# A change to a kernel

A Trainium2 kernel in raw Bass. Each change is traced through the code before it is run; then its result is given, and at the end why.

## The inputs

From the reference program:

~~~python
kernel_name = 'mk_seq_postln_d2_jaxref_r8_89d953'
~~~

The reference program's inputs, by name, type and shape:

~~~text
L0_attn_x: float32 [32, 256, 128]
L0_attn_w_qkv: float32 [384, 128]
L0_attn_w_out: float32 [128, 128]
L0_attn_b_out: float32 [128]
L0_ffn_W_fc: float32 [512, 128]
L0_ffn_ln_w: float32 [512]
L0_ffn_ln_b: float32 [512]
L0_ffn_W_proj: float32 [128, 512]
L1_attn_ln_g: float32 [128]
L1_attn_ln_b: float32 [128]
L1_attn_W_kv: float32 [128, 256]
L1_attn_W_x: float32 [16, 16]
L1_attn_W_xa: float32 [16, 16]
L1_attn_W_out: float32 [128, 128]
L1_ffn_w_gate: int32 [384, 128]
L1_ffn_w_up: int32 [384, 128]
L1_ffn_w_down: int32 [128, 384]
~~~

## The kernel

This version passes the check below. Parts that the changes do not touch are left out, as marked.

~~~python
import numpy as np
import concourse.bass as bass
from concourse import mybir
from contextlib import ExitStack
FP32 = mybir.dt.float32
BF16 = mybir.dt.bfloat16
INT32 = mybir.dt.int32
ALU = mybir.AluOpType
ACT = mybir.ActivationFunctionType
AX = mybir.AxisListType
P = 128
D = 128
TOK = 256
TILES = TOK // P
HEADS = 16
HD = D // HEADS
PAIRS = HEADS // 2
# ... lines 18 to 22 left out
RUNS = ((0, 3), (3, 2), (5, 1))
HEAD_ROWS = USED * HD
TILE_ROWS = 64
SLOTS = TILE_ROWS // HD
SHIFT_ROW = HEAD_ROWS
# ... lines 28 to 48 stand in the diff
        self.half, self.odd, self.first = half, odd, first
    def plus(self, k):
        n = self.odd + k
        return Batch(self.half + n // 2 if n // 2 else self.half, n % 2, self.first + k)
    def number(self):
        return self.half * 2 + self.odd if self.odd else self.half * 2
def wait(eng, sem, count):
    if isinstance(count, int) and count <= 0:
        return
    eng.wait_ge(sem, count)
def wait_apart(eng, sem, count):
    if not isinstance(count, int):
        count = eng.to_reg(count)
        eng.wait_ge(sem, 1)
    wait(eng, sem, count)
def wait_for_x(sp, before, writes, b, name="x_ready"):
    if isinstance(b.half, int):
        sp.wait_ge(before.sems[name], (b.number() + 1) * writes)
class Phase:
    def __init__(self, core, name):
        self.n, self.core, self.name = core.n, core, name
# ... lines 70 to 84 left out
    def loop(self, first=FIRST, left=4):
# ... lines 86 to 88 left out
def times(i, k, n):
    if isinstance(i.half, int):
        return max(0, min(n, 2 * i.half + i.odd + k + 1))
    assert i.first + i.odd + k >= 0, "no wait in a loop is for less than one"
    return i.half * 2 + (i.odd + k + 1)
# ... lines 94 to 104 left out
        sb = self.sb
        self.bank = [ctx.enter_context(nc.psum_tensor(f"bank{k}", [P, BANK], FP32)) for k in range(8)]
# ... lines 107 to 110 left out
        self.ident = sb("ident", [P, P])
        self.ident_bf = sb("ident_bf", [P, P], BF16)
# ... lines 113 to 121 left out
        self.cols = sb("cols", [P, 10])
        self.w1_kv = sb("w1_kv", [P, 2, D])
        self.w1_qk = sb("w1_qk", [P, D])
# ... lines 125 to 133 left out
        self.stack = [sb(f"stack{k}", [P, 2, PAIRS, TOK], BF16) for k in range(2)]
        self.k_stack = [t[:, 0, :, :] for t in self.stack]
        self.q_stack = [t[:, 1, :, :] for t in self.stack]
    def sb(self, name, shape, dt=FP32):
        return self.ctx.enter_context(self.nc.sbuf_tensor(name, shape, dt))
    def sem(self, name):
        return self.ctx.enter_context(self.nc.semaphore(name))
def prepare(nc, core, w, scratch, ctx):
    bank = core.bank
    early, late = Phase(core, "early"), Phase(core, "late")
    def sb(name, shape, dt=FP32):
        return ctx.enter_context(nc.sbuf_tensor(name, shape, dt, side="right"))
# ... lines 146 to 179 left out
    scaled_ready = late.sem("scaled_ready")
# ... lines 181 to 199 left out
    def _(sp):
# ... lines 201 to 205 left out
        to = core.x_all[:, :, :, :].rearrange("p b t d -> p (b t) d")
# ... lines 207 to 230 left out
        for stack in core.stack:
# ... lines 232 to 292 left out
        for k, to in enumerate((core.w1_gate, core.w1_up, core.w1_down)):
# ... lines 294 to 346 left out
def attention(nc, core, layer, banks, scratch, ctx, x_dram=None, before=None):
    n = core.n
    first = layer == 0
    sides = 2 if first else 1
    scale = float(1.0 / np.sqrt(np.float32(HD))) if first else 1.0
    half_heads = HEADS // 2
    b = [core.bank[k] for k in banks]
    s1, s2 = (b[0:3], b[3:5]) if first else (b[0:2], b[2:4])
    pv, m0, m1 = (b[5:6], b[6], b[7]) if first else (b[4:7], b[7], b[7])
# ... lines 356 to 358 left out
    slots = Slots(first)
    writes = 10 if first else 2 * len(RUNS)
    reads = 1 if first else 4
    def sb(name, shape, dt=FP32):
        return ctx.enter_context(nc.sbuf_tensor(f"{name}_{layer}", shape, dt))
    phase = Phase(core, f"attn{layer}")
    sem = phase.sem
    x_in = [sb(f"x_in{k}", [P, TILES, D]) for k in range(2)]
    x_t = [sb(f"x_t{k}", [P, TOK]) for k in range(2)]
    turned = sb("turned", [P, sides, 2, TOK]) if first else None
# ... lines 369 to 376 stand in the diff
    stats = sb("stats", [P, TILES, 6])
    moments = sb("moments", [P, TILES, 2])
# ... lines 379 to 387 left out
    else:
        v_in = sb("v_in", [P, TILES, D])
# ... lines 390 to 397 left out
    ones_ready = sem("ones_ready")
    x_loaded = [sem(f"x_loaded{k}") for k in range(2)]
    xt_in_psum = sem("xt_in_psum")
    xt_ready = sem("xt_ready")
    x_v_ready = sem("x_v_ready") if first else None
    qk_in_psum = sem("qk_in_psum")
    qk_taken = sem("qk_taken")
    exact_ready = sem("exact_ready") if first else None
    part0_ready = sem("part0_ready")
    rest_ready = sem("rest_ready")
    part1_ready = sem("part1_ready")
    var_ready = sem("var_ready")
    parts_ready = sem("parts_ready")
    parts_written = sem("parts_written")
    stacked = [sem(f"stacked{k}") for k in range(2)]
    v_in_psum = sem("v_in_psum")
    v_taken = sem("v_taken")
    values_ready = None if first else sem("values_ready")
    max_in_psum = sem("max_in_psum")
    max_done = sem("max_done")
    shifts_in_psum = sem("shifts_in_psum")
    shift_rows_ready = sem("shift_rows_ready")
    shifted = [sem(f"shifted{k}") for k in range(2)]
# ... lines 421 to 424 left out
    pv_taken = sem("pv_taken")
    scaled_ready = None if first else sem("scaled_ready")
# ... lines 427 to 429 left out
    o_ready = sem("o_ready")
    ot_in_psum = sem("ot_in_psum")
    ot_ready = sem("ot_ready")
    out_in_psum = sem("out_in_psum")
    added_ready = sem("added_ready") if first else None
    y_ready = sem("y_ready")
# ... lines 436 to 441 left out
    def s1_bank(s):
        return s1[s1_order[s]]
# ... lines 444 to 449 stand in the diff
    def head_before(b, h):
        k = banked.index(h) - len(pv)
        return (b.number() if k >= 0 else b.number() - 1) * half_heads + (banked[k] // 2 + 1), banked[k] % 2
    def stack_rows(parity, rows=HEAD_ROWS):
        return slice(parity * TILE_ROWS, parity * TILE_ROWS + rows)
    @phase.engine("sync")
    def _(sp):
        source = x_dram.rearrange("b (t p) d -> b p t d", p=P) if first else None
        def shift_rows_in(b, hf):
# ... lines 459 to 464 stand in the diff
                src = parts[b.odd][:, k:k + 1, sides - 1, :]
                if m > 1:
                    src = src.broadcast_to([P, m, TOK])
                sp.dma_start(scratch[0, s:s + m, :, :].rearrange("s r n -> r s n"), src).then_inc(parts_written, 16)
                sp.dma_start(scratch[1, s:s + m, :, :].rearrange("s r n -> r s n"),
                             parts[b.odd][:, Q_PART[s]:Q_PART[s] + m, 0, :]).then_inc(parts_written, 16)
        def parts_out_in_stack_order(b):
            for parity in range(2):
                split = parts[b.odd][parity * TILE_ROWS:(parity + 1) * TILE_ROWS, :, :, :]
                for s, m in RUNS[:2]:
                    q = K_PART[s]
                    to = scratch[:, parity, s:s + m, :, :].rearrange("e s r n -> e r s n")
                    sp.dma_start(to[0], split[:, 0:m, 1, :]).then_inc(parts_written, 16)
                    sp.dma_start(to[1], split[:, q:q + 1, 0, :].broadcast_to([TILE_ROWS, m, TOK])).then_inc(parts_written, 16)
                k_and_q = split.rearrange("p k e n -> p (k e) n")[:, 1:5:3, :]
                sp.dma_start(scratch[:, parity, USED - 1, :, :].rearrange("e r n -> r e n"), k_and_q).then_inc(parts_written, 16)
        def stack_in(b, i, on, hf):
            if on(0):
                wait_apart(sp, s_in_psum, i.number() * HEADS + half_heads * (hf + 1))
            prs = slice(4 * hf, 4 * hf + 4)
            if first:
                src = scratch.rearrange("e a s (d r) n -> e (a s d) r n", r=PAIRS)[:, :, prs, :]
                sp.dma_start(core.stack[b.odd][:, :, prs, :].rearrange("p e r n -> p e (r n)"),
                             src.rearrange("e p r n -> p e (r n)")).then_inc(stacked[hf], 16)
                return
            for parity in range(2):
                for side, to in ((0, core.k_stack[b.odd][stack_rows(parity), prs, :]),
                                 (1, core.q_stack[b.odd][stack_rows(parity), prs, :])):
                    src = scratch[side, :, parity * 64:(parity + 1) * 64, :].rearrange(
                        "s (d r) n -> s d r n", r=PAIRS)[:, :, prs, :].rearrange("s d r n -> s d (r n)")
                    sp.dma_start(to.rearrange("q r n -> q (r n)"), src).then_inc(stacked[hf], 16)
        def step(i, on):
            if on(4):
                b = i.plus(4)
                if before:
                    wait_for_x(sp, before, TILES, b, "xh_ready")
# ... lines 501 to 507 stand in the diff
                wait_apart(sp, parts_ready, times(i, 2, n))
# ... lines 509 to 511 left out
                    parts_out_in_stack_order(b)
                else:
# ... lines 514 to 521 stand in the diff
    @phase.engine("gpsimd")
    def _(pool):
        def add_bias(i):
            pool.wait_ge(core.x_all_loaded, 16 * core.x_all_loads)
            wait(pool, y_ready, times(i, -2, n))
# ... lines 527 to 529 left out
        def mix_values(i, t, k):
            if t == 0 and k == 0:
                pool.wait_ge(v_taken, times(i, 1, n))
                wait(pool, pv_done, times(i, -1, n) * HEADS)
            heads = slice(k * half_heads, (k + 1) * half_heads)
            pool.tensor_tensor(values[i.plus(1).odd][:, t, heads, 0:D], core.mix[:, heads, :],
                               v_in[:, t, :].unsqueeze(1).broadcast_to([P, half_heads, D]),
                               op=ALU.mult).then_inc(values_ready, 1)
        def add_odd(b, h):
            pool.wait_ge(scaled_ready, (b.number() * half_heads + (h + 1) // 2) * TILES)
            wait(pool, odd_added, b.number() * (half_heads - 1) + (h - 3) // 2)
# ... lines 541 to 559 left out
        def keep_x_for_v(i):
            b = i.plus(2)
            pool.wait_ge(xt_ready, times(i, 2, n))
            wait(pool, v_in_psum, times(i, 0, n))
            pool.tensor_tensor(x_v[b.odd][:, :], x_t[b.odd][:, :], core.zeros[:, :], op=ALU.add).then_inc(x_v_ready, 1)
        def step0(i, on):
# ... lines 566 to 571 left out
            if on(slots.split):
                split(i.plus(slots.split))
        def step1(i, on):
            for s in range(HEADS):
# ... lines 576 to 579 left out
                if s == 1 and on(-1):
                    add_odd(i.plus(-1), HEADS - 3)
# ... lines 582 to 591 stand in the diff
            zeros = core.zeros[:, :].unsqueeze(1).broadcast_to([P, sides, TOK])
            pool.wait_ge(qk_taken, times(b, 0, n) * sides)
            if not first:
                pool.wait_ge(part0_ready, times(b, 0, n))
                wait(pool, part1_ready, times(b, -1, n))
                pool.tensor_tensor(rest[:, :, :], exact[:, :, :], parts[b.odd][:, 0, :, :], op=ALU.subtract).then_inc(rest_ready, 1)
                return
            pool.tensor_tensor(exact[:, :, :], turned[:, :, 0, :], turned[:, :, 1, :], op=ALU.add).then_inc(exact_ready, 1)
            pool.wait_ge(exact_ready, times(b, 0, n))
            wait(pool, parts_written, times(b, -2, n) * (16 * writes))
            pool.tensor_tensor(parts[b.odd][:, 0, :, :], exact[:, :, :], zeros, op=ALU.add).then_inc(part0_ready, 1)
            pool.wait_ge(part0_ready, times(b, 0, n))
            pool.tensor_tensor(rest[:, :, :], exact[:, :, :], parts[b.odd][:, 0, :, :], op=ALU.subtract).then_inc(rest_ready, 1)
            pool.wait_ge(rest_ready, times(b, 0, n))
            pool.tensor_tensor(parts[b.odd][:, 1, :, :], rest[:, :, :], zeros, op=ALU.add).then_inc(part1_ready, 1)
            pool.wait_ge(part1_ready, times(b, 0, n))
            last_part(b)
        def last_part(b):
            if not first:
                pool.wait_ge(part1_ready, times(b, 0, n))
            pool.tensor_tensor(parts[b.odd][:, 2, :, :], rest[:, :, :], parts[b.odd][:, 1, :, :], op=ALU.subtract).then_inc(parts_ready, 1)
        return step0 if first else step1
    @phase.engine("scalar")
    def _(act):
        def shift_rows_out(b, hf):
# ... lines 617 to 622 stand in the diff
        def scale_head(b, h):
            act.wait_ge(recips_ready, b.number() * HEADS + (h + 1))
            if h > 8:
                wait(act, odd_added, b.number() * (half_heads - 1) + (h - 9) // 2)
            else:
                wait(act, odd_added, b.number() * (half_heads - 1))
            for t in range(TILES):
                to = o_odd[b.odd][:, t, :] if h == 1 else scaled[:, h // 2 % 4, t, :]
                act.activation(to, pv_bank(h)[:, t * (D + 1):t * (D + 1) + D], ACT.Copy,
                               scale=recips[:, h % 2, t:t + 1]).then_inc(scaled_ready, 1)
        def norm(b, ts=range(TILES)):
            act.wait_ge(rstd_ready, b.number() + 1)
            act.wait_ge(norm_shift_ready, b.number() + 1)
            for t in ts:
                act.activation(core.x_all[:, b.number(), t, :], y[:, t, :], ACT.Identity, scale=rstd[:, t:t + 1],
# ... lines 638 to 657 stand in the diff
                if first and s in (slots.norm, slots.norm + 1) and on(-2):
                    norm(i.plus(-2), (s - slots.norm,))
                if first and s == slots.v + 1 and on(1):
# ... lines 661 to 663 left out
                    act.activation(values[b.odd][:, :, :, 0:HD],
                                   m0[:, 0:TOK].rearrange("p (t h d) -> p t h d", t=TILES, d=HD),
                                   ACT.Copy).then_inc(v_taken, 1)
# ... lines 667 to 680 stand in the diff
                    if first:
# ... lines 682 to 688 stand in the diff
                if on(0):
                    act.wait_ge(s_in_psum, i.number() * HEADS + (s + 1))
# ... lines 691 to 694 left out
                    act.activation(probs[:, s % RING, :, :].rearrange("p t n -> p (t n)"), s2[s % 2][:, :], ACT.Exp,
                                   scale=scale).then_inc(exp_done, 1)
# ... lines 697 to 700 left out
    def _(dve):
        def sum_head(b, h):
            dve.wait_ge(recips_ready, b.number() * HEADS + (h + 1))
            wait(dve, pv_taken, (b.number() * half_heads + h // 2) * TILES)
            for t in range(TILES):
                part = pv_bank(h)[:, t * (D + 1):t * (D + 1) + D]
                if h == 0:
                    dve.tensor_scalar(o_even[b.odd][:, t, :], part, recips[:, h % 2, t:t + 1], None,
                                      ALU.mult).then_inc(pv_taken, 1)
# ... lines 710 to 716 left out
        def scale_heads(i, sub):
            dve.wait_ge(recips_ready, times(i, -1, n))
            wait(dve, ot_in_psum, times(i, -2, n))
            to = o[:, :, :].rearrange("p t (r e a d) -> p (t r) e a d", r=regions, e=2, d=HD)
            heads = m1[:, :].rearrange("p (q a e c) -> p q a e c", a=4, e=2, c=VW // 2)
            factors = recips[:, :, sub].rearrange("p (q a) -> p q a", a=4)
            dve.tensor_tensor(to[:, :, sub, :, :], heads[:, :, :, sub, 0:HD],
                              factors.unsqueeze(3).broadcast_to([P, TILES * regions, 4, HD]),
                              op=ALU.mult).then_inc(o_ready, 1)
        def recip_head(b, h):
            dve.wait_ge(pv_done, b.number() * HEADS + (h + 1))
            if h % 2:
                wait(dve, scaled_ready, (b.number() * half_heads + h // 2) * TILES)
            else:
                wait(dve, pv_taken, (b.number() * half_heads + h // 2) * TILES)
            sums = pv_bank(h)[:, 0:TILES * (D + 1)].rearrange("p (t c) -> p t c", t=TILES)[:, :, D]
# ... lines 733 to 741 stand in the diff
                if s == slots.heads and on(-1):
                    recip_heads(i)
                if not first and on(0 if s >= 4 else -1):
                    b, h = (i, s - 4) if s >= 4 else (i.plus(-1), s + HEADS - 4)
# ... lines 746 to 753 stand in the diff
                if first and s in (slots.q, slots.k) and on(3):
                    side = int(s == slots.k)
                    dve.wait_ge(qk_in_psum, times(i, 2, n) * 2 + (side + 1))
                    wait(dve, exact_ready, times(i, 2, n))
                    dve.tensor_tensor(turned[:, side, :, :], (m1, m0)[side][:, :].rearrange("p (v n) -> p v n", v=2),
                                      core.rope[:, :, :], op=ALU.mult).then_inc(qk_taken, 1)
                if s == slots.out and on(-1):
# ... lines 761 to 765 left out
                    dve.tensor_tensor(y[:, :, :], m1[:, 0:TOK].rearrange("p (t d) -> p t d", t=TILES),
                                      added[:, :, :] if first else core.x_all[:, b.number(), :, :],
                                      op=ALU.add).then_inc(y_ready, 1)
                if s == (slots.out + 1) % HEADS and on(-slots.stats_lag):
                    k = -slots.stats_lag
                    wait_apart(dve, y_ready, times(i, k, n))
                    for t in range(TILES):
                        dve.bn_stats(stats[:, t, :], y[:, t, :]).then_inc(stats_ready, 1)
                if s == (slots.out + 2) % HEADS and on(-slots.factor_lag):
                    k = -slots.factor_lag
                    wait_apart(dve, var_ready, times(i, k - 1, n))
                    wait_apart(dve, minus_mean_ready, times(i, k - 1, n))
                    wait_apart(dve, stats_ready, times(i, k, n) * TILES)
# ... lines 779 to 785 stand in the diff
            else:
                dve.memset(v[:, :, :, D:D + 1], 1.0).then_inc(ones_ready, 1)
        if first:
            for k, v in enumerate(values):
                dve.wait_ge(ones_ready, k + 1)
                dve.memset(v[:, :, :, HD:HD + 1], 1.0).then_inc(ones_ready, 1)
        return step
    @phase.engine("tensor")
    def _(pe):
        def shifts_turned(b, hf):
# ... lines 796 to 803 stand in the diff
            if t == 0:
                if g == 0:
                    pe.wait_ge(v_taken, b.number() + 1)
                pe.wait_ge(exp_done, b.number() * HEADS + 4 * (g + 1))
                if sub == 0:
                    wait(pe, pv_taken, b.number() * regions + r)
# ... lines 810 to 818 left out
        def half_of_products(b, h, half, k):
            q, t = k // TILES, k % TILES
            rows = slice(half * TILE_ROWS, (half + 1) * TILE_ROWS)
            return pe.matmul(pv_bank(h)[:, q * (D + 1):(q + 1) * (D + 1)], probs[rows, h % RING, t, q * P:(q + 1) * P],
                             values[b.odd][rows, t, h, :], start=(half == 0 and k == 0),
                             stop=(half == 1 and t == TILES - 1), skip_group_check=True)
        def lower_product(b, h, k):
            if k == 0:
                if h == 0:
# ... lines 828 to 835 stand in the diff
                    wait(pe, scaled_ready if odd else pv_taken, count * TILES)
            product = half_of_products(b, h, 0, k)
            if k == TILES * TILES - 1:
                product.then_inc(half_done, 1)
        def upper_product(b, h, k):
            if k == 0:
                pe.wait_ge(half_done, b.number() * HEADS + (h + 1))
            product = half_of_products(b, h, 1, k)
            if k == TILES * TILES - 1:
# ... lines 845 to 852 stand in the diff
                              core.q_stack[b.odd][rows, s // 2, :], start=True, stop=True)
            if t == TILES - 1:
                score.then_inc(s_in_psum, 1)
        def first_score(b, s, t):
            if t == 0:
                if s % half_heads == 0:
                    pe.wait_ge(stacked[s // half_heads], b.number() * (16 * reads) + 16 * reads)
                wait(pe, max_done, s1_free(b, s))
            h = s ^ 1
            rows = stack_rows(h % 2)
            score = pe.matmul(s1_bank(s)[:, t * TOK:(t + 1) * TOK], core.q_stack[b.odd][rows, h // 2, t * P:(t + 1) * P],
                              core.k_stack[b.odd][rows, h // 2, :], start=True, stop=True)
            if t == TILES - 1:
                score.then_inc(max_in_psum, 1)
        def both_scores(i, on, s):
            for t in range(TILES):
                if on(0):
                    second_score(i, s, t)
                if on(1):
                    first_score(i.plus(1), s, t)
        def rows_together(i, on, s):
            def lower(k):
                if on(0 if s >= 2 else -1):
                    lower_product(i if s >= 2 else i.plus(-1), (s - 2) % HEADS, k)
# ... lines 877 to 888 stand in the diff
            for k in range(TILES * TILES):
                lower(k)
                upper(k)
        def others_of_first(i, on, s):
            if s == slots.shifts1 and on(0):
                wait(pe, xt_ready, times(i, 3, n))
                shifts_turned(i, 1)
            if s in (slots.q, slots.k) and on(3):
                b = i.plus(3)
                side = int(s == slots.k)
                if side == 0:
                    pe.wait_ge(xt_ready, times(i, 3, n))
                    wait(pe, y_ready, times(i, -2, n))
                else:
                    wait(pe, shift_rows_ready, times(i, 0, n) * 2)
                    wait(pe, xt_ready, times(i, 3, n))
# ... lines 905 to 907 left out
                last.then_inc(qk_in_psum, 1)
# ... lines 909 to 927 left out
            if s == slots.ot and on(-1):
# ... lines 929 to 931 left out
                last.then_inc(ot_in_psum, 1)
            if s == slots.shifts0 and on(1):
                wait(pe, o_ready, times(i, -1, n) * 2)
                wait(pe, qk_taken, times(i, 3, n) * 2 - 1)
                shifts_turned(i.plus(1), 0)
            if s == slots.xt and on(slots.xt_ahead):
                b = i.plus(slots.xt_ahead)
                pe.wait_ge(x_loaded[b.odd], (b.half + 1) * 16)
                wait(pe, v_taken, times(i, 0, n))
                wait(pe, qk_taken, times(i, 2, n) * 2)
                for t in range(TILES):
                    last = pe.transpose(m0[:, t * P:(t + 1) * P], x_in[b.odd][:, t, :], core.ident[:, :])
                last.then_inc(xt_in_psum, 1)
            if s == slots.out and on(-1):
                pe.wait_ge(ot_ready, times(i, -1, n))
                if on(1):
                    pe.wait_ge(shift_rows_ready, i.plus(1).number() * 2 + 1)
                for t in range(TILES):
                    last = pe.matmul(m1[:, t * P:(t + 1) * P], o_t[:, t * P:(t + 1) * P], core.w0_out[:, :],
# ... lines 951 to 1008 stand in the diff
                    others_of_first(i, on, s)
                else:
# ... lines 1011 to 1021 left out
def ffn0(nc, core, before, ctx):
# ... lines 1023 to 1029 left out
    def sb(name, shape, dt=FP32):
        return ctx.enter_context(nc.sbuf_tensor(f"{name}_f0", shape, dt, side="right"))
    phase = Phase(core, "ffn0")
    sem = phase.sem
    x_in = [sb(f"x_in{k}", [P, TILES, D]) for k in range(2)]
    x_t = [sb(f"x_t{k}", [P, TOK]) for k in range(2)]
# ... lines 1036 to 1050 left out
    x_loaded = [sem(f"x_loaded{k}") for k in range(2)]
    xt_in_psum = sem("xt_in_psum")
    xt_ready = sem("xt_ready")
# ... lines 1054 to 1063 left out
    y_ready = sem("y_ready")
# ... lines 1065 to 1108 left out
    def _(act):
        def step(i, on):
# ... lines 1111 to 1130 left out
            if on(-2):
                b = i.plus(-2)
                act.wait_ge(norm_shift_ready, times(i, -2, n))
                for t in range(TILES):
                    act.activation(core.xh_all[:, b.number(), t, :], y[b.odd][:, t, :], ACT.Identity,
                                   scale=y_rstd[b.odd][:, 1, t:t + 1], bias=norm_shift[b.odd][:, t:t + 1]).then_inc(xh_ready, 1)
# ... lines 1137 to 1228 left out
def ffn1(nc, core, out, before, ctx):
# ... lines 1230 to 1234 left out
    def sb(name, shape, dt=FP32):
        return ctx.enter_context(nc.sbuf_tensor(f"{name}_f1", shape, dt, side="right"))
    phase = Phase(core, "ffn1")
    sem = phase.sem
    x_in = [sb(f"x_in{k}", [P, TILES, D]) for k in range(2)]
    x_t = [sb(f"x_t{k}", [P, TOK]) for k in range(2)]
# ... lines 1241 to 1248 left out
    x_loaded = [sem(f"x_loaded{k}") for k in range(2)]
    xt_in_psum = sem("xt_in_psum")
    xt_ready = sem("xt_ready")
# ... lines 1252 to 1255 left out
    y_ready = sem("y_ready")
# ... lines 1257 to 1361 left out
def program(core, kind, eng, phases):
    early, late, attn0, ffn0_, attn1, ffn1_ = phases
    n = core.n
    assert n % 2 == 0 and n >= 12
    def final(on_kind, phase, **counts):
        if kind == on_kind:
            for name, count in counts.items():
                eng.wait_ge(phase.sems[name], count)
# ... lines 1370 to 1402 left out
    attn1.begin(kind, eng)
    attn1.at(-4, -3)
    ffn0_.at(n - 8)
    if kind == "sync":
        ffn0_.at(n - 7, n - 6, n - 5)
        final("sync", attn0, s_in_psum=n * HEADS, stacked0=n * 16, stacked1=n * 16)
        attn1.at(-2)
    else:
        attn1.at(-2)
        ffn0_.at(n - 7, n - 6, n - 5)
    ffn0_.at(n - 4, n - 3, n - 2, n - 1)
    final("tensor", ffn0_, h_ready=n * 2)
# ... lines 1415 to 1421 stand in the diff
    attn1.loop()
    attn1.at(n - 4, n - 3, n - 2)
    ffn1_.begin(kind, eng)
    final("tensor", attn1, max_done=n * HEADS)
    ffn1_.at(-3, -2)
    attn1.at(n - 1)
    final("tensor", attn1, exp_done=n * HEADS)
    ffn1_.at(-1)
    attn1.at(n)
    final("tensor", attn1, pv_taken=n * HEADS, scaled_ready=n * HEADS, y_ready=n, shift_rows_ready=2 * n)
    final("vector", attn1, x_ready=n * TILES)
    ffn1_.at(0, 1)
    final("sync", attn1, x_ready=n * TILES)
    ffn1_.loop()
    ffn1_.at(n - 4, n - 3, n - 2, n - 1, n)
    final("sync", ffn1_, stored0=n // 2 * 16, stored1=n // 2 * 16)
def build(nc, x, weights, out):
    n = x.shape[0]
    in_stack_order = nc.dram_tensor("score_parts0", (2, 2, SLOTS, TILE_ROWS, TOK), BF16, kind="Internal").ap()
    by_slot = nc.dram_tensor("score_parts1", (2, USED, P, TOK), BF16, kind="Internal").ap()
    w = dict(weights, x=x)
    w["rope"] = nc.inline_tensor(rope_tables(), name="rope_tables").ap()
    with ExitStack() as ctx:
        core = Core(nc, ctx, n)
# ... lines 1446 to 1451 left out
        attn1 = attention(nc, core, 1, (2, 3, 5, 0, 7, 1, 4, 6), by_slot, places[3], before=ffn0_)
# ... lines 1453 to 1489 left out
~~~

## The check

Each version is built for the chip and then run in the instruction-level simulator with its race detector on. The run must end, and the outputs must be finite and agree with the reference within bounds. A version can fail by a data race, a semaphore race, a deadlock, NaN or inf, wrong values, a read of memory that it has not written, or a refusal by the build. The simulator fills memory that was never written with NaN and refuses most reads of bytes that still belong to an earlier tile.

## Change 1, to the kernel above

~~~diff
--- before.py
+++ after.py
@@ -28,21 +28,22 @@
 RING = 8
 VW = 32
 BESIDE = 2
+LEAD = 4
 SHIFTS_AT = 2 * TOK
 class Slots:
     def __init__(self, first):
-        self.shifts1 = 2 if first else 1
-        self.shifts0 = 10 if first else 9
+        self.shifts1 = 2 if first else None
+        self.shifts0 = 10 if first else 13
         self.v, self.v_ahead = (12, 1) if first else (13, 2)
-        self.xt, self.xt_ahead = (0, 3) if first else (13, 3)
-        self.q, self.q_ahead = (4, 3) if first else (1, 2)
+        self.xt, self.xt_ahead = (0, 3) if first else (8, 3)
+        self.q, self.q_ahead = (4, 3) if first else (11, 3)
         self.k = 6 if first else None
         self.heads = 8 if first else None
-        self.ot = 10 if first else 9
+        self.ot = 10 if first else 8
         self.out = 14 if first else 11
         self.norm, self.norm_lag = (5, 2) if first else (15, 1)
         self.stats_lag, self.factor_lag = (1, 2) if first else (1, 1)
-        self.split = 3 if first else 2
+        self.split = 3
 FIRST = 2
 class Batch:
     def __init__(self, half, odd, first=FIRST):
@@ -369,8 +370,12 @@
     exact = sb("exact", [P, sides, TOK])
     rest = sb("rest", [P, sides, TOK])
     parts = [sb(f"parts{k}", [P, 3, sides, TOK], BF16) for k in range(2)]
-    shifts = sb("shifts", [P, TILES, 2, half_heads if first else P], BF16)
-    shift_rows = [sb(f"shift_rows{k}", [half_heads, TOK], BF16) for k in range(2)]
+    if first:
+        shifts = sb("shifts", [P, TILES, 2, half_heads], BF16)
+        shift_rows = [sb(f"shift_rows{k}", [half_heads, TOK], BF16) for k in range(2)]
+    else:
+        shifts = [sb(f"shifts{k}", [P, TILES, P], BF16) for k in range(2)]
+        shift_rows = sb("shift_rows", [HEADS, TOK], BF16)
     probs = sb("probs", [P, RING, TILES, TOK])
     added = sb("added", [P, TILES, D]) if first else None
     y = sb("y", [P, TILES, D])
@@ -444,6 +449,17 @@
     def s1_free(b, s):
         ago = min(k for k in range(1, HEADS + 1) if s1_order[(s - k) % HEADS] == s1_order[s])
         return b.number() * HEADS + (s - ago + 1)
+    def first_scores_at(i, on, s):
+        if first:
+            return [(i.plus(1), s)] if on(1) else []
+        lead_in = isinstance(i.half, int) and i.number() < 0
+        if s < HEADS - LEAD:
+            scores = [(i.plus(1), s + LEAD)] if on(1) else []
+        else:
+            scores = [(i.plus(2), s + LEAD - HEADS)] if on(2) and not (lead_in and i.number() == -2) else []
+        if lead_in and i.number() == -1 and s == 0:
+            scores = [(i.plus(1), k) for k in range(LEAD)] + scores
+        return scores
     banked = [h for h in range(HEADS) if h != BESIDE]
     def pv_bank(h):
         return m0 if h == BESIDE else pv[banked.index(h) % len(pv)]
@@ -459,6 +475,10 @@
             wait_apart(sp, shift_rows_ready, b.number() * 2 + (hf + 1))
             rows = core.stack[b.odd][SHIFT_ROW:SHIFT_ROW + TILE_ROWS + 1:TILE_ROWS, 1, 4 * hf:4 * hf + 4, :]
             sp.dma_start(rows.rearrange("q r n -> q (r n)"), shift_rows[hf][:, :]).then_inc(shifted[hf], 16)
+        def all_shift_rows_in(b):
+            wait_apart(sp, shift_rows_ready, b.number() + 1)
+            rows = core.stack[b.odd][SHIFT_ROW:SHIFT_ROW + TILE_ROWS + 1:TILE_ROWS, 1, :, :]
+            sp.dma_start(rows.rearrange("q r n -> q (r n)"), shift_rows[:, :]).then_inc(shifted[0], 16)
         def parts_out(b):
             for s, m in RUNS:
                 k = K_PART[s]
@@ -501,7 +521,7 @@
                 wait_apart(sp, xt_in_psum, times(i, 2, n))
                 src = source[b.number(), :, :, :] if first else core.xh_all[:, b.number(), :, :]
                 sp.dma_start(x_in[b.odd][:, :, :], src).then_inc(x_loaded[b.odd], 16)
-            if on(0):
+            if first and on(0):
                 shift_rows_in(i, 1)
             if on(2):
                 b = i.plus(2)
@@ -514,8 +534,10 @@
                     parts_out(b)
                 wait_apart(sp, parts_written, times(i, 2, n) * (16 * writes))
                 stack_in(b, i, on, 0)
-            if on(1):
+            if first and on(1):
                 shift_rows_in(i.plus(1), 0)
+            if not first and on(1):
+                all_shift_rows_in(i.plus(1))
             if on(2):
                 stack_in(i.plus(2), i, on, 1)
         return step
@@ -582,10 +604,10 @@
                 if s == 3 and on(-1):
                     add_odd(i.plus(-1), HEADS - 1)
                     add_both(i.plus(-1))
-                if s == 2 and on(slots.split):
+                if s == 13 and on(slots.split):
                     split(i.plus(slots.split))
-                if s == 5 and on(slots.split):
-                    last_part(i.plus(slots.split))
+                if s == 1 and on(slots.split - 1):
+                    last_part(i.plus(slots.split - 1))
                 if s in (4, 6, 8, 10) and on(1):
                     mix_values(i, (s - 4) // 4, s // 2 % 2)
         def split(b):
@@ -617,6 +639,11 @@
             act.wait_ge(shifts_in_psum, b.number() * 2 + (hf + 1))
             wait(act, shifted[hf], b.number() * 16)
             act.activation(shift_rows[hf][:, :], (m1, m0)[hf][:, :].bitcast(BF16)[0:half_heads, SHIFTS_AT:SHIFTS_AT + TOK], ACT.Copy).then_inc(shift_rows_ready, 1)
+        def all_shift_rows_out(b):
+            act.wait_ge(shifts_in_psum, b.number() + 1)
+            wait(act, shifted[0], b.number() * 16)
+            act.activation(shift_rows[:, :], m0[:, :].bitcast(BF16)[0:HEADS, SHIFTS_AT:SHIFTS_AT + TOK],
+                           ACT.Copy).then_inc(shift_rows_ready, 1)
         def take_heads(b, r):
             act.wait_ge(pv_done, b.number() * groups + 2 * (r + 1))
             act.activation(heads_t[b.odd][:, r, :], pv[0][:, 0:TOK], ACT.Copy).then_inc(pv_taken, 1)
@@ -638,20 +665,25 @@
                                bias=norm_shift[:, t:t + 1]).then_inc(x_ready, 1)
         def take_qk(b):
             act.wait_ge(qk_in_psum, times(b, 0, n))
+            wait(act, y_ready, times(b, -4, n))
             wait(act, rest_ready, times(b, -1, n))
-            act.activation(exact[:, 0, :], m1[:, 0:TOK], ACT.Copy).then_inc(qk_taken, 1)
-            wait(act, parts_written, times(b, -1, n) * (16 * writes))
-            act.activation(parts[b.odd][:, 0, 0, :], m1[:, 0:TOK], ACT.Copy).then_inc(part0_ready, 1)
+            act.activation(exact[:, 0, :], m1[:, TOK:2 * TOK], ACT.Copy).then_inc(qk_taken, 1)
+        def first_part(b):
+            wait(act, parts_written, times(b, -2, n) * (16 * writes))
+            act.wait_ge(qk_taken, times(b, 0, n))
+            act.activation(parts[b.odd][:, 0, 0, :], exact[:, 0, :], ACT.Copy).then_inc(part0_ready, 1)
         def second_part(b):
             act.wait_ge(rest_ready, times(b, 0, n))
             act.activation(parts[b.odd][:, 1, 0, :], rest[:, 0, :], ACT.Copy).then_inc(part1_ready, 1)
         def step(i, on):
             for s in range(HEADS):
-                if not first and s == slots.q and on(slots.q_ahead):
+                if not first and s == slots.q + 1 and on(slots.q_ahead):
                     take_qk(i.plus(slots.q_ahead))
-                if not first and s == 4 and on(slots.q_ahead):
-                    second_part(i.plus(slots.q_ahead))
-                if s == slots.shifts1 and on(0):
+                if not first and s == slots.q + 2 and on(slots.q_ahead):
+                    first_part(i.plus(slots.q_ahead))
+                if not first and s == 0 and on(slots.q_ahead - 1):
+                    second_part(i.plus(slots.q_ahead - 1))
+                if first and s == slots.shifts1 and on(0):
                     shift_rows_out(i, 1)
                 if s == 4 and first and on(-1):
                     take_heads(i.plus(-1), 1)
@@ -667,14 +699,16 @@
                 if not first and s == 15 and on(slots.v_ahead):
                     act.wait_ge(v_in_psum, times(i, slots.v_ahead, n))
                     wait(act, values_ready, times(i, 1, n) * (2 * TILES))
-                    act.activation(v_in[:, :, :].rearrange("p t d -> p (t d)"), m0[:, TOK:2 * TOK], ACT.Copy).then_inc(v_taken, 1)
+                    act.activation(v_in[:, :, :].rearrange("p t d -> p (t d)"), m0[:, 0:TOK], ACT.Copy).then_inc(v_taken, 1)
                 if s == 12 and first and on(0):
                     take_heads(i, 0)
                 if s == slots.ot + (1 if first else 0) and on(-1):
                     act.wait_ge(ot_in_psum, times(i, -1, n))
                     act.activation(o_t[:, :], m1[:, 0:TOK], ACT.Copy).then_inc(ot_ready, 1)
-                if s == slots.shifts0 and on(1):
+                if first and s == slots.shifts0 and on(1):
                     shift_rows_out(i.plus(1), 0)
+                if not first and s == slots.shifts0 and on(1):
+                    all_shift_rows_out(i.plus(1))
                 if s == slots.xt + (1 if first else 0) and on(slots.xt_ahead):
                     b = i.plus(slots.xt_ahead)
                     act.wait_ge(xt_in_psum, times(i, slots.xt_ahead, n))
@@ -682,7 +716,7 @@
                         wait(act, x_v_ready, times(i, 1, n))
                         act.activation(x_t[b.odd][:, :], m0[:, 0:TOK], ACT.Copy).then_inc(xt_ready, 1)
                     else:
-                        act.activation(x_t[b.odd][:, :], m1[:, 0:TOK], ACT.Identity, scale=core.cols[:, 8:9],
+                        act.activation(x_t[b.odd][:, :], m1[:, TOK:2 * TOK], ACT.Identity, scale=core.cols[:, 8:9],
                                        bias=core.cols[:, 9:10]).then_inc(xt_ready, 1)
                 if not first and s % 2 and on(0 if s > 4 else -1):
                     scale_head(i if s > 4 else i.plus(-1), (s - 4) % HEADS)
@@ -733,9 +767,12 @@
             dve.reciprocal(recips[:, h % 2, :], sums).then_inc(recips_ready, 1)
         def max_of_head(b, s):
             h = s ^ 1
-            hf, col = h // half_heads, h % 2 * 4 + h // 2 % 4
+            if first:
+                to = shifts[:, :, h // half_heads, h % 2 * 4 + h // 2 % 4]
+            else:
+                to = shifts[b.odd][:, :, h % 2 * PAIRS + h // 2]
             dve.wait_ge(max_in_psum, b.number() * HEADS + (s + 1))
-            dve.tensor_reduce(shifts[:, :, hf, col], s1_bank(s)[:, :].rearrange("p (t n) -> p t n", t=TILES),
+            dve.tensor_reduce(to, s1_bank(s)[:, :].rearrange("p (t n) -> p t n", t=TILES),
                               op=ALU.max, axis=AX.X, negate=True).then_inc(max_done, 1)
         def step(i, on):
             for s in range(HEADS):
@@ -746,8 +783,8 @@
                     recip_head(b, h)
                     if h % 2 == 0:
                         sum_head(b, h)
-                if on(1):
-                    max_of_head(i.plus(1), s)
+                for b, k in first_scores_at(i, on, s):
+                    max_of_head(b, k)
                 if s == slots.heads and on(-1):
                     for sub in range(2):
                         scale_heads(i, sub)
@@ -779,7 +816,8 @@
                     for t in range(TILES):
                         dve.bn_aggr(moments[:, t, :], stats[:, t, :]).then_inc(moments_ready, 1)
         if not first:
-            dve.memset(shifts[:, :, :, half_heads:P], 0.0).then_inc(ones_ready, 1)
+            for k in range(2):
+                dve.memset(shifts[k][:, :, HEADS:P], 0.0).then_inc(ones_ready, 1)
         for v in values:
             if first:
                 dve.memset(v[:, :, :, HD:VW], 0.0).then_inc(ones_ready, 1)
@@ -796,8 +834,14 @@
             pe.wait_ge(max_done, b.number() * HEADS + half_heads * (hf + 1))
             for t in range(TILES):
                 to = SHIFTS_AT + t * P
-                last = pe.transpose((m1, m0)[hf][:, :].bitcast(BF16)[0:half_heads if first else P, to:to + P], shifts[:, t, hf, :],
+                last = pe.transpose((m1, m0)[hf][:, :].bitcast(BF16)[0:half_heads, to:to + P], shifts[:, t, hf, :],
                                     core.ident_bf[:, :])
+            last.then_inc(shifts_in_psum, 1)
+        def all_shifts_turned(b):
+            pe.wait_ge(max_done, (b.number() + 1) * HEADS)
+            for t in range(TILES):
+                to = SHIFTS_AT + t * P
+                last = pe.transpose(m0[:, :].bitcast(BF16)[0:P, to:to + P], shifts[b.odd][:, t, :], core.ident_bf[:, :])
             last.then_inc(shifts_in_psum, 1)
         def products_by_group(b, g, t):
             r, sub = g // 2, g % 2
@@ -828,8 +872,7 @@
                     pe.wait_ge(values_ready, (b.number() + 1) * (2 * TILES))
                 pe.wait_ge(exp_done, b.number() * HEADS + (h + 1))
                 if h == BESIDE:
-                    pe.wait_ge(shift_rows_ready, (b.number() + 1) * 2)
-                    pe.wait_ge(part0_ready, times(b, 2, n))
+                    pe.wait_ge(shift_rows_ready, b.number() + 1)
                     pe.wait_ge(v_taken, times(b, 1, n))
                 else:
                     count, odd = head_before(b, h)
@@ -845,8 +888,10 @@
                 product.then_inc(pv_done, 1)
         def second_score(b, s, t):
             if t == 0:
-                if s % half_heads == 0:
+                if first and s % half_heads == 0:
                     pe.wait_ge(shifted[s // half_heads], b.number() * 16 + 16)
+                if not first and s == 0:
+                    pe.wait_ge(shifted[0], b.number() * 16 + 16)
                 wait(pe, exp_done, b.number() * HEADS + (s - 1))
             rows = stack_rows(s % 2, HEAD_ROWS + 1)
             score = pe.matmul(s2[s % 2][:, t * TOK:(t + 1) * TOK], core.k_stack[b.odd][rows, s // 2, t * P:(t + 1) * P],
@@ -877,12 +922,16 @@
             def upper(k):
                 if on(0 if s >= 3 else -1):
                     upper_product(i if s >= 3 else i.plus(-1), (s - 3) % HEADS, k)
+            *before, ahead = first_scores_at(i, on, s) or [None]
             def score(row_tile, t):
                 if s % 2 == row_tile:
                     if on(0):
                         second_score(i, s, t)
-                elif on(1):
-                    first_score(i.plus(1), s, t)
+                elif ahead:
+                    first_score(*ahead, t)
+            for b, k in before:
+                for t in range(TILES):
+                    first_score(b, k, t)
             for t in range(TILES):
                 score(s % 2, t)
                 score(1 - s % 2, t)
@@ -951,58 +1000,45 @@
                                      start=True, stop=True)
                 last.then_inc(out_in_psum, 1)
         def others_of_second(i, on, s):
-            if s == 1 and on(0):
-                pe.wait_ge(shift_rows_ready, i.number() * 2 + 1)
+            if s == slots.ot and (on(-1) or on(3)):
                 wait(pe, v_taken, times(i, 1, n))
-                wait(pe, xt_ready, times(i, 2, n))
-                shifts_turned(i, 1)
+                wait(pe, shift_rows_ready, times(i, 0, n))
+                if on(0):
+                    pe.wait_ge(pv_taken, (i.number() * half_heads + (BESIDE // 2 + 1)) * TILES)
+            if s == slots.xt and on(3):
+                b = i.plus(3)
+                pe.wait_ge(x_loaded[b.odd], (b.half + 1) * 16)
+                for t in range(TILES):
+                    last = pe.transpose(m1[:, TOK + t * P:TOK + (t + 1) * P], x_in[b.odd][:, t, :], core.ident[:, :])
+                last.then_inc(xt_in_psum, 1)
+            if s == slots.ot and on(-1):
+                pe.wait_ge(o_ready, times(i, -1, n))
+                for t in range(TILES):
+                    last = pe.transpose(m1[:, t * P:(t + 1) * P], o[:, t, :], core.ident[:, :])
+                last.then_inc(ot_in_psum, 1)
+            if s == slots.q and (on(slots.q_ahead) or on(-1)):
+                wait(pe, xt_ready, times(i, slots.q_ahead, n))
+                wait(pe, ot_ready, times(i, -1, n))
             if s == slots.q and on(slots.q_ahead):
                 b = i.plus(slots.q_ahead)
-                pe.wait_ge(xt_ready, times(i, slots.q_ahead, n))
-                wait(pe, v_taken, times(i, 1, n))
-                pe.matmul(m1[:, 0:TOK], core.w1_qk[:, :], x_t[b.odd][:, :], start=True, stop=True).then_inc(qk_in_psum, 1)
-            if s == slots.shifts0 and on(1):
-                wait(pe, part0_ready, times(i, 2, n))
-                wait(pe, shift_rows_ready, times(i, 0, n) * 2)
-                wait(pe, v_taken, times(i, 1, n))
-                wait(pe, y_ready, times(i, -2, n))
-                if on(0):
-                    pe.wait_ge(pv_taken, (i.number() * half_heads + (BESIDE // 2 + 1)) * TILES)
-                shifts_turned(i.plus(1), 0)
-            if s == slots.ot and on(-1):
-                pe.wait_ge(o_ready, times(i, -1, n))
-                wait(pe, y_ready, times(i, -2, n))
-                if on(0):
-                    pe.wait_ge(pv_taken, (i.number() * half_heads + (BESIDE // 2 + 1)) * TILES)
-                for t in range(TILES):
-                    last = pe.transpose(m1[:, t * P:(t + 1) * P], o[:, t, :], core.ident[:, :])
-                last.then_inc(ot_in_psum, 1)
+                pe.matmul(m1[:, TOK:2 * TOK], core.w1_qk[:, :], x_t[b.odd][:, :], start=True, stop=True).then_inc(qk_in_psum, 1)
             if s == slots.out and on(-1):
-                pe.wait_ge(ot_ready, times(i, -1, n))
-                if on(1):
-                    pe.wait_ge(shift_rows_ready, i.plus(1).number() * 2 + 1)
                 for t in range(TILES):
                     last = pe.matmul(m1[:, t * P:(t + 1) * P], o_t[:, t * P:(t + 1) * P], core.w1_out[:, :],
                                      start=True, stop=True)
                 last.then_inc(out_in_psum, 1)
-            if s == slots.v and (on(slots.v_ahead) or on(3)):
+            if s == slots.v and (on(slots.v_ahead) or on(1)):
                 wait(pe, y_ready, times(i, -1, n))
-                wait(pe, part0_ready, times(i, 2, n))
-                if on(1):
-                    pe.wait_ge(shift_rows_ready, i.plus(1).number() * 2 + 1)
+                wait(pe, qk_taken, times(i, slots.q_ahead, n))
             if s == slots.v and on(slots.v_ahead):
                 b = i.plus(slots.v_ahead)
                 pe.wait_ge(xt_ready, times(i, slots.v_ahead, n))
                 for t in range(TILES):
-                    last = pe.matmul(m0[:, TOK + t * P:TOK + (t + 1) * P], x_t[b.odd][:, t * P:(t + 1) * P],
+                    last = pe.matmul(m0[:, t * P:(t + 1) * P], x_t[b.odd][:, t * P:(t + 1) * P],
                                      core.w1_kv[:, 1, :], start=True, stop=True)
                 last.then_inc(v_in_psum, 1)
-            if s == slots.xt and on(3):
-                b = i.plus(3)
-                pe.wait_ge(x_loaded[b.odd], (b.half + 1) * 16)
-                for t in range(TILES):
-                    last = pe.transpose(m1[:, t * P:(t + 1) * P], x_in[b.odd][:, t, :], core.ident[:, :])
-                last.then_inc(xt_in_psum, 1)
+            if s == slots.shifts0 and on(1):
+                all_shifts_turned(i.plus(1))
         def step(i, on):
             for s in range(HEADS):
                 if first:
@@ -1415,7 +1451,7 @@
     attn1.at(-1)
     ffn0_.at(n, n + 1)
     final("tensor", ffn0_, y_ready=n * TILES)
-    final("tensor", attn1, ones_ready=3)
+    final("tensor", attn1, ones_ready=4)
     final("vector", ffn0_, x_ready=n * TILES)
     attn1.at(0, 1)
     final("sync", ffn0_, xh_ready=n * TILES)
~~~

### Trace

1. Hunks in order.
- `LEAD = 4`. `Slots` for attn1: shifts0 13, xt (8, 3), q (11, 3), ot 8, split 3, no shifts1.
- attn1 gets two `shifts` tiles [P, 2, P] and one `shift_rows` [16, 256].
- `first_scores_at` runs first scores four slots earlier.
- sync: `all_shift_rows_in`, one DMA per batch on `shifted[0]`.
- gpsimd: `split` at s 13, `last_part` at s 1 one step later.
- scalar: `all_shift_rows_out`; `take_qk` divided into `take_qk` and `first_part`; the V, Q and xt column ranges swap.
- vector: `max_of_head` target, two memsets.
- tensor: `all_shifts_turned`, new waits in `lower_product` and `second_score`, `others_of_second` rewritten.
- program: `ones_ready=4`.

2. Do first scores cover every (batch, s) once and in order? At step -2 the s>=12 branch is suppressed. At step -1, s=0 gives batch 0 k=0..3 and then (0,4); s=11 gives (0,15); s=12..15 give (1,0..3). A middle step i gives (i+1, 4..15) and then (i+2, 0..3). At step n-2, `on(2)` is false, so only (n-1, 4..15) run. Vector and tensor share the function, so the counts `b.number() * HEADS + (s + 1)` agree.

3. Could stack loading block this? At step i, s=12, `first_score` needs `stacked[0]` for batch i+2. Sync issues that after `s_in_psum` reaches 16i+8, met by second scores s=0..7 of the same step. It is issued before `all_shift_rows_in(i+1)`, which waits for the s=13 turn. No cycle arises. The shift-row write follows a wait for 16i+8, so `second_score` of batch i-1 has finished with that parity.

4. Bank use, m0 = m1 = b[7]. At s=4 and 5, BESIDE writes columns 0..257, after `shift_rows_ready >= b+1` and `v_taken` for b+1. At s=8, `v_taken`, `shift_rows_ready` and `pv_taken` are awaited; xt goes to 256..511 and ot to 0..255. Does ScalarE read xt while ot is being written? Its step takes ot first, waiting for `ot_in_psum`, which follows both transposes.

5. At s=11 PE waits for `xt_ready` and `ot_ready`, then writes q and out. VectorE reads out after `out_in_psum`; `take_qk` waits for `y_ready, times(b, -4, n)`, which is batch i-1, so the two readers do not collide. At s=13, `y_ready` and `qk_taken` precede v and the turn. ScalarE reads shifts only after `shifts_in_psum`, hence after the v matmuls too: PSUM writes of matmuls land in issue order, as the Trainium skill's PSUM page states. The bank is guarded.

6. The split chain. ScalarE `first_part(i+3)` at s=13 waits for `parts_written` of b-2 and for `qk_taken`, closing its own read of `exact`. Pool `split` waits for `part0_ready`, and for `part1_ready` of b-1 before rewriting `rest`. `second_part` at s=0 and `last_part` at s=1 of the next step produce `parts_ready` for i+2, exactly what sync awaits there. `take_qk` waits for `rest_ready` of b-1 before overwriting `exact`. Whether the attn1 tiles written from step -3 on overlay earlier tiles is decided in left-out lines.

7. `shifts` tiles. Columns 16..127 are zeroed by two memsets, plus one for each of two `values` tiles: 2+2=4, which matches `ones_ready=4`. The first turn is at step -1, before that final wait, but `max_done >= 16` comes from VectorE instructions behind the memsets on a strict FIFO engine. The tile of parity i is rewritten for i+2 at s=12 of step i only after `max_in_psum`, issued by PE after the turn of batch i.

8. Layout of the shift rows. Column `h % 2 * 4 + h // 2 % 4` becomes `h % 2 * PAIRS + h // 2`. Row q*8+r goes to stack row 48+64q, pair r, which is head 2r+q. Source and destination both hold 16×256 bf16 elements. The PSUM read is 0:16 at bf16 columns 512..767, inside the 1024 of the bank.

9. Counting `shift_rows_ready` in attn1. Formerly `shift_rows_out` ran twice per batch, giving 2n. Now both calls carry `if first and ...`, and the only remaining attn1 producer is `all_shift_rows_out`: one `.then_inc(shift_rows_ready, 1)` per batch, called under `not first and s == slots.shifts0 and on(1)`. Step -1 gives 1, step 0 gives 2, step n-2 gives n. Steps n-1 and n give none, since `on(1)` is false. The total is n.

10. Consumers of that count. `all_shift_rows_in` waits for b+1, `lower_product` for b+1, and s=8 for `times(i, 0, n)`; all are met. In `program`, after `attn1.at(n)`, stands `final("tensor", attn1, pv_taken=n * HEADS, scaled_ready=n * HEADS, y_ready=n, shift_rows_ready=2 * n)`. The last hunk changes only `ones_ready`, so this line stays.

11. Can the count still reach 2n? `final` emits `eng.wait_ge(phase.sems[name], count)` for kind "tensor". With n >= 12 the tensor queue waits for 2n, at least 24, while the semaphore ends at n. `shift_rows_out` no longer runs in attn1, and no printed line adds another increment. By contrast `pv_taken` gets 8 heads × 2 tiles = 16 per batch, which fits `n * HEADS`, and `y_ready` gets n. Only this term is unmet.

12. What follows: PE stops before `ffn1_.at(0, 1)`, so ffn1's matmuls from there on never run, `stored0` and `stored1` never reach their final counts, and sync waits for ever.

13. Weighing. The bank schedule, the part chain and the lead-in close on printed waits. The stale `shift_rows_ready=2 * n` against n increments is certain on every schedule. No earlier race or refusal was found in the printed lines. The forecast is a deadlock at PE's final attn1 wait.

Verdict before the run: it deadlocks (chance of passing: 3 in 100).

### Result

The version failed with a data race.

~~~text
PsumBankConflict: PSUM bank conflict (core 0): PE WRITE(bank6) and the earlier Activation READ(bank6) both use PSUM bank 6, partitions 0-31, and nothing orders them: the earlier instruction is Activation instruction #1032 and engine PE is only synchronized with Activation instructions through #1031.
Prior Instruction I-2905 : ACT Activation wait:S[qk_in_psum_attn1]>=1 out=[dt.float32@exact_1_set:[[256, 128], [1, 256]]] in=[dt.float32@bank6_set+256:[[512, 128], [1, 256]], 0, 1, 0] func=ActivationFunctionType.Copy  update:S[qk_taken_attn1]++1
Current Instruction I-9071 :  PE Matmult wait:S[x_loaded1_attn1]>=16 out=[dt.float32@bank6_set+256:[[512, 128], [1, 128]]] in=[dt.float32@ident_set:[[128, 128], [1, 128]], dt.float32@x_in1_1_set:[[256, 128], [1, 128]]] start_tensor_calc=True stop_tensor_calc=True is_transpose=True tile_size=(128, 128) tile_position=(0, 0) 
~~~

## Trying a fix

PE overwrites bank6 with the `xt` transpose while only synchronized with Activation through #1031; the unordered read is #1032, `take_qk` of batch 0 (`qk_in_psum_attn1` >= 1). The write waits for `x_loaded1_attn1`, so it is batch 1, at step -2, s=8. Batch 0's read belongs to step -3, s=12. `qk_taken` is awaited only under `slots.v`, guarded by `on(slots.v_ahead) or on(1)`: at step -3 these ask for batches -1 and -2, so nothing waits. Raising `q_ahead` to 3 set this off. PE must await `times(i, 2, n)` reads before s=8; placing that beside the other bank waits covers every step. Separately, `shift_rows_ready=2 * n` in the last `final` is stale: `all_shift_rows_out` adds only n, as steps 9 to 11 count.

~~~diff
--- before.py
+++ after.py
@@ -1002,4 +1002,5 @@
         def others_of_second(i, on, s):
             if s == slots.ot and (on(-1) or on(3)):
+                wait(pe, qk_taken, times(i, 2, n))
                 wait(pe, v_taken, times(i, 1, n))
                 wait(pe, shift_rows_ready, times(i, 0, n))
@@ -1465,5 +1466,5 @@
     ffn1_.at(-1)
     attn1.at(n)
-    final("tensor", attn1, pv_taken=n * HEADS, scaled_ready=n * HEADS, y_ready=n, shift_rows_ready=2 * n)
+    final("tensor", attn1, pv_taken=n * HEADS, scaled_ready=n * HEADS, y_ready=n, shift_rows_ready=n)
     final("vector", attn1, x_ready=n * TILES)
     ffn1_.at(0, 1)
~~~

At step -2 PE now waits for one `qk_taken`, which ScalarE gives at step -3, so no cycle arises; later steps wait for a count that the s=13 guard has already required. The final wait for n shift rows equals the increments made. The risk left is a second fault hidden behind the first, most likely in the earlier writes of `exact` and `parts` over older tiles or in left-out waits. The printed bank uses otherwise close, so passing is likelier than not. Chance of passing: 77 in 100.

The patched version failed with a data race.

~~~text
RaceCondition: Single-core race (core 0)
WRITE(rest_1) without proper synchronization with prior op READ(rest_1) which is Pool instruction #486, but this WRITE is only synchronized with Pool instructions through #484.
Prior Instruction I-1286 :  PL TensorTensor wait:S[part1_ready_attn1]>=1 out=[dt.bfloat16@parts0_1_set+512:[[768, 128], [1, 256]]] in=[dt.float32@rest_1_set:[[256, 128], [1, 256]], dt.bfloat16@parts0_1_set+256:[[768, 128], [1, 256]]] op=AluOpType.subtract  update:S[parts_ready_attn1]++1
Current Instruction I-1290 :  PL TensorTensor wait:S[part1_ready_attn1]>=1 out=[dt.float32@rest_1_set:[[256, 128], [1, 256]]] in=[dt.float32@exact_1_set:[[256, 128], [1, 256]], dt.bfloat16@parts1_1_set:[[768, 128], [1, 256]]] op=AluOpType.subtract  update:S[rest_ready_attn1]++1
~~~

### A second try, on top of the first

The bank6 conflict no longer shows; another race hidden behind it does. Pool's second `split` write of `rest_1` is ordered only through Pool #484, while the read is Pool #486, `last_part(0)` making `parts_ready_attn1`. `split(b)` waits for `part1_ready` of b-1, which ScalarE makes before that read; a later place in Pool's queue does not order it here. Formerly `take_qk` waited for `parts_written` of b-1, hence for `parts_ready`, before `part0_ready`; change 1 relaxed that to `times(b, -2, n)` and lost the link. Step 6 took `part1_ready` as enough. `split` must wait for `parts_ready` of b-1, which keeps the earlier parts and the looser DMA wait. For `exact`, `rest_ready` of b-1 follows `first_part` and `split`, so that tile needs nothing.

~~~diff
--- before.py
+++ after.py
@@ -617,4 +617,5 @@
                 pool.wait_ge(part0_ready, times(b, 0, n))
                 wait(pool, part1_ready, times(b, -1, n))
+                wait(pool, parts_ready, times(b, -1, n))
                 pool.tensor_tensor(rest[:, :, :], exact[:, :, :], parts[b.odd][:, 0, :, :], op=ALU.subtract).then_inc(rest_ready, 1)
                 return
~~~

`last_part(i+2)` stands at s=1 and `split(i+3)` at s=13 of one step, so the awaited increment is always issued earlier and no cycle arises; batch 0 asks for zero and emits no wait. The new wait closes the read of `rest_1` fully. The remaining risk is a further ordering that Pool or ScalarE drew from the old `parts_written` wait in left-out lines, such as tiles `o` or `odd` sums. That risk is moderate, so passing is favoured. Chance of passing: 76 in 100.

The patched version passed the check.

The check found no race or deadlock in the patched version, which was not run on a chip. The patch adds two waits, corrects one final count and keeps the whole change. Beside `parts_ready`, the kept `part1_ready` wait is redundant, since `last_part` already waits for it. The final count `n` was not run alone. The risks forecast in left-out lines were guesses and did not appear.

## Why change 1 failed

The deciding rule stands in the message and in the Trainium skill's PSUM page: two engines on one bank and quadrant need an order. Before the change, Q was written at slot 1 of step -2, and `part0_ready`, raised after both reads of `m1`, was awaited at slot 13 before the next transpose.

On a chip an overlap raises `PSUM_COLLISION` and a colliding read mostly returns wrong data. Whether the timing overlaps there was not run.

The second message carries a rule of the check: a Pool write over bytes that an earlier Pool instruction reads needs that instruction's completion, reached directly or through a chain of waits. Place in the queue does not count. `part1_ready` is what the reader waits for, so it shows only that the read may start; `parts_ready` shows that it has ended. That a chip needs this second wait is not shown. The two Pool instructions in the message cover 128 partitions each, and `rest`, which the first reads and the second writes, is taken whole by both, so each Q7 core reads and later rewrites its own 16 partitions. By the Trainium skill's GPSIMD page a core finishes its share of one instruction before it starts the next. The wait is owed to the check.

The trace in hindsight. Step 5 closed with "The bank is guarded" after taking only a middle step. It assumed that the slot 13 `qk_taken` wait always precedes the next slot 8. Step 4 listed the slot 8 waits without asking whether `take_qk` had finished reading. Putting i = -3 and then i = -2 into the `on(...)` guards and `times` shows the skipped wait and two zero counts.

Step 6 followed ScalarE's read of `rest` but not Pool's own in `last_part`. Listing both readers, and asking which semaphore each raises when it ends, shows the gap.

Steps 9 to 12 found a real further fault: `shift_rows_ready=2 * n` against n increments. The patched version waits for n. That wait comes at the end of attn1, so step 13 erred in ranking it first; both races are first met in the lead-in, long before. Step 13 also erred in saying that the bank schedule, the part chain and the lead-in close on printed waits.

The tail skips a wait too, but leaves no gap. Step n-1 skips the slot 13 `y_ready` wait, before the `ot` transposes of step n. PE is already ordered there: at slot 1 of step n `lower_product` for head 15 waits for the `pv_taken` of head 12, which VectorE raises at slot 0 of step n, behind its slot 11 read of `m1` in step n-1.

To carry over. When a pipeline change moves work to an earlier step and leaves its buffer-free wait under another stage's `on(...)` guard, evaluate guard and count for the first trips, where the producer already runs and the guarding stage does not. When it loosens a wait, look for every other order that the old wait carried, and see that each overwrite is ordered, directly or through a chain of waits, after the end of every reader.
